# A change to a kernel

A Trainium2 kernel in Tile for eight cores. Each change is traced through the code before it is run; then its result is given, and at the end why.

## The inputs

From the reference program:

~~~python
kernel_name = 'mk_macaron_d1_jaxref_r8_f6351e'
~~~

The reference program's inputs, by name, type and shape, before any split over the cores:

~~~text
L0_attn_x: bfloat16 [32, 256, 128]
L0_attn_W_in: bfloat16 [128, 512]
L0_attn_b_in: bfloat16 [512]
L0_attn_conv_w: bfloat16 [256, 1, 4]
L0_attn_conv_b: bfloat16 [256]
L0_attn_W_xp: bfloat16 [256, 32]
L0_attn_b_xp: bfloat16 [32]
L0_attn_W_dt: bfloat16 [256, 256]
L0_attn_b_dt: bfloat16 [256]
L0_attn_A_log: bfloat16 [256, 16]
L0_attn_D_skip: bfloat16 [256]
L0_attn_W_out: bfloat16 [256, 128]
L0_attn_b_out: bfloat16 [128]
L0_attn_alpha: bfloat16 [128]
L0_attn_beta: bfloat16 [128]
L0_ffn_Wg: bfloat16 [128, 8]
L0_ffn_W1: bfloat16 [8, 128, 176]
L0_ffn_W2: bfloat16 [8, 128, 176]
L0_ffn_W3: bfloat16 [8, 176, 128]
L0_ffn_Ws1: bfloat16 [128, 352]
L0_ffn_Ws2: bfloat16 [128, 352]
L0_ffn_Ws3: bfloat16 [352, 128]
~~~

## The kernel

This version passes the check below.

~~~python
import contextlib
import concourse.bass as bass
from concourse import mybir
AF = mybir.ActivationFunctionType
ALU = mybir.AluOpType
AX = mybir.AxisListType
BF = mybir.dt.bfloat16
F32 = mybir.dt.float32
C = 128
E = 8
H = 176
HS = 352
HE = E * H
HT = HE + HS
NJ = 14
DI = 256
NS = 16
HALF = 512
QTR = 256
GROUPS = [list(range(8))]
ORDER = [11, 12, 13] + list(range(11))
def input_shard_spec():
    return {"L0_attn_x": (("core_a", "core_b", "hbm"), None, None)}
def _pieces():
    out = []
    for j in range(11):
        lo, hi = j * 128, (j + 1) * 128
        es = [e for e in range(E) if e * H < hi and (e + 1) * H > lo]
        out.append([(e, max(lo, e * H), min(hi, (e + 1) * H)) for e in es])
    return out
def _run(*gens):
    live = [[g, n] for g, n in gens]
    while live:
        for it in list(live):
            for _ in range(it[1]):
                try:
                    next(it[0])
                except StopIteration:
                    live.remove(it)
                    break
def kernel(tc, ins, outs):
    nc = tc.nc
    out = outs[0]
    I = {k.replace("L0_attn_", "").replace("L0_ffn_", "f_"): v for k, v in ins.items()}
    pieces = _pieces()
    ctx = contextlib.ExitStack()
    with ctx:
        K = ctx.enter_context(tc.sbuf_pool(name="const", bufs=1))
        W = ctx.enter_context(tc.sbuf_pool(name="work", bufs=2))
        PS = ctx.enter_context(tc.psum_pool(name="ps", bufs=4))
        def bank(tag, bufs):
            return lambda name: PS.tile([128, HALF], F32, name=name, tag=tag, bufs=bufs)
        mmtile, xtile, acctile, smtile = bank("mm", 3), bank("x", 2), bank("acc", 2), bank("sm", 1)
        urgent = tc.high_priority
        xtm = K.tile([128, 4, 2, C], BF, name="xtm")
        xv = I["x"][:, :, :].rearrange("b (k p) c -> k b p c", p=2)
        for h in range(2):
            nc.sync.dma_start(out=xtm[:, 2 * h:2 * h + 2], in_=xv[:, 2 * h:2 * h + 2])
        wg = K.tile([128, E], BF, name="wg")
        w1 = K.tile([128, HT], BF, name="w1")
        w2 = K.tile([128, HT], BF, name="w2")
        w3 = K.tile([128, NJ, C], BF, name="w3")
        alog = K.tile([128, 2, NS], BF, name="alog")
        nc.scalar.dma_start(out=alog[:], in_=I["A_log"][:, :].rearrange("(k p) s -> p k s", p=128))
        nc.sync.dma_start(out=w1[:, HE:], in_=I["f_Ws1"][:, :])
        nc.sync.dma_start(out=w2[:, HE:], in_=I["f_Ws2"][:, :])
        nc.sync.dma_start(out=wg[:], in_=I["f_Wg"][:, :])
        nc.sync.dma_start(out=w2[:, :HE].rearrange("c (e h) -> c e h", e=E),
                          in_=I["f_W2"][:, :, :].rearrange("e c h -> c e h"))
        nc.sync.dma_start(out=w1[:, :HE].rearrange("c (e h) -> c e h", e=E),
                          in_=I["f_W1"][:, :, :].rearrange("e c h -> c e h"))
        nc.sync.dma_start(out=w3[:, 11:13, :], in_=I["f_Ws3"][0:256, :].rearrange("(j p) c -> p j c", p=128))
        nc.sync.dma_start(out=w3[:96, 13, :], in_=I["f_Ws3"][256:352, :])
        nc.sync.dma_start(out=w3[:, :11, :],
                          in_=I["f_W3"][:, :, :].rearrange("e h c -> (e h) c").rearrange("(j p) c -> p j c", p=128))
        ident = K.tile([128, 128], BF, name="ident")
        identf = K.tile([128, 128], F32, name="identf")
        pexp = K.tile([128, 8], F32, name="pexp")
        ones = K.tile([1, HALF], BF, name="ones")
        wgf = K.tile([128, E], F32, name="wgf")
        warm = K.tile([1, 8], F32, name="warm")
        acol = K.tile([128, 2, NS], F32, name="acol")
        nc.scalar.activation(acol[:], alog[:], AF.Exp)
        nc.vector.tensor_scalar(acol[:], acol[:], -1.0, None, ALU.mult)
        nc.scalar.activation(warm[:, 0:1], acol[0:1, 0, 0:1], AF.Silu)
        wsrc = K.tile([128, HALF], BF, name="wsrc")
        nc.vector.memset(wsrc[:], 0.0)
        heat = mmtile("heat")
        for n in range(12):
            nc.tensor.matmul(heat[:], lhsT=wsrc[:, :128], rhs=wsrc[:], start=n == 0, stop=n == 11)
        nc.vector.memset(pexp[:, 0:4], -0.5)
        nc.vector.memset(pexp[:, 4:8], 0.5)
        nc.vector.memset(identf[:], 1.0)
        nc.gpsimd.affine_select(out=identf[:], in_=identf[:], pattern=[[1, 128]], compare_op=ALU.is_equal,
                                fill=0.0, base=0, channel_multiplier=-1)
        nc.vector.tensor_copy(ident[:], identf[:])
        nc.vector.memset(ones[:], 1.0)
        bpieces = [(j, p) for j in range(11) if len(pieces[j]) > 1 for p in pieces[j]]
        w2p = K.tile([128, len(bpieces), 128], BF, name="w2p")
        w2lhs = {}
        for i, (j, (e, lo, hi)) in enumerate(bpieces):
            w2lhs[j, e] = w2p[:, i, :]
        for j in range(11):
            if len(pieces[j]) == 1:
                w2lhs[j, pieces[j][0][0]] = w2[:, j * 128:(j + 1) * 128]
        def build_w2p():
            nc.gpsimd.memset(w2p[:], 0.0)
            nc.vector.tensor_copy(wgf[:], wg[:])
            yield
            for i, (j, (e, lo, hi)) in enumerate(bpieces):
                nc.gpsimd.tensor_copy(w2p[:, i, lo - j * 128:hi - j * 128], w2[:, lo:hi])
                if i % 4 == 3:
                    yield
        def scale_w3():
            nc.vector.tensor_scalar(w3[:, 11:13, :], w3[:, 11:13, :], 0.5, None, ALU.mult)
            nc.vector.tensor_scalar(w3[:96, 13, :], w3[:96, 13, :], 0.5, None, ALU.mult)
            nc.vector.tensor_scalar(w3[:, :11, :], w3[:, :11, :], 0.5, None, ALU.mult)
        M = {}
        def mamba_consts():
            win = K.tile([128, 2 * DI], BF, name="win")
            nc.sync.dma_start(out=win[:], in_=I["W_in"][:, :])
            cwT = K.tile([4, DI], BF, name="cwT")
            nc.gpsimd.dma_start(out=cwT[:], in_=I["conv_w"][:, 0, :].rearrange("d k -> k d"))
            bin4 = K.tile([4, DI], BF, name="bin4")
            nc.sync.dma_start(out=bin4[:], in_=I["b_in"][None, 0:DI].to_broadcast((4, DI)))
            rows = K.tile([8, 128], BF, name="rows")
            for r, ap in ((0, I["b_in"][DI:2 * DI]), (2, I["conv_b"][:]), (4, I["b_dt"][:]), (6, I["D_skip"][:])):
                nc.sync.dma_start(out=rows[r:r + 2, :], in_=ap.rearrange("(k p) -> k p", p=128))
            ab = K.tile([128, 2, C], BF, name="ab")
            nc.sync.dma_start(out=ab[:, 0, :], in_=I["alpha"][None, :].to_broadcast((128, C)))
            nc.sync.dma_start(out=ab[:, 1, :], in_=I["beta"][None, :].to_broadcast((128, C)))
            wxp = K.tile([128, 2, 2 * NS], BF, name="wxp")
            nc.sync.dma_start(out=wxp[:], in_=I["W_xp"][:, :].rearrange("(k p) d -> p k d", p=128))
            wdt = K.tile([128, 2, DI], BF, name="wdt")
            nc.sync.dma_start(out=wdt[:], in_=I["W_dt"][:, :].rearrange("(k p) d -> p k d", p=128))
            bxp = K.tile([1, 2 * NS], BF, name="bxp")
            nc.sync.dma_start(out=bxp[:], in_=I["b_xp"][None, :])
            wout = K.tile([128, 2, C], BF, name="wout")
            nc.sync.dma_start(out=wout[:], in_=I["W_out"][:, :].rearrange("(k p) d -> p k d", p=128))
            bout = K.tile([1, C], BF, name="bout")
            nc.sync.dma_start(out=bout[:], in_=I["b_out"][None, :])
            yield
            cmask = K.tile([4, 2, 2, 128], BF, name="cmask")
            nc.gpsimd.memset(cmask[:], 1.0)
            nc.gpsimd.affine_select(out=cmask[:], in_=cmask[:], pattern=[[1, 2], [0, 2], [2, 128]],
                                    compare_op=ALU.is_ge, fill=0.0, base=-3, channel_multiplier=1)
            yield
            cps = smtile("cps")
            nc.tensor.matmul(cps[:, 0:8], lhsT=rows[:, :], rhs=ident[:8, :8], start=True, stop=True)
            cols = K.tile([128, 8], F32, name="cols")
            nc.vector.tensor_copy(cols[:], cps[:, 0:8])
            dD = K.tile([128, 2, 128], BF, name="dD")
            for k in range(2):
                nc.vector.tensor_scalar(dD[:, k, :], ident[:], cols[:, 6 + k:7 + k], None, ALU.mult)
            yield
            wk = K.tile([128, 4, DI], BF, name="wk")
            for k in range(4):
                cwb = smtile("cwb")
                nc.tensor.matmul(cwb[:, :DI], lhsT=ident[:4, k:k + 1].to_broadcast((4, 128)), rhs=cwT[:], start=True, stop=True)
                nc.vector.tensor_tensor(wk[:, k, :], cwb[:, :DI], win[:, :DI], ALU.mult)
                yield
            cwb4 = K.tile([4, DI], BF, name="cwb4")
            nc.vector.tensor_tensor(cwb4[:], cwT[:], bin4[:], ALU.mult)
            M.update(win=win, wk=wk, cwb4=cwb4, cmask=cmask, cols=cols, dD=dD, wxp=wxp, wdt=wdt, bxp=bxp,
                     wout=wout, bout=bout, ab=ab)
            yield
        def token_stats(src, mamba):
            bn = W.tile([128, 4, 6], F32, name="bn")
            mv = W.tile([128, 4, 2], F32, name="mv", bufs=3)
            for t in range(4):
                nc.vector.bn_stats(out=bn[:, t, :], in_=src[t])
            for t in range(4):
                nc.vector.bn_aggr(out=mv[:, t, :], in_=bn[:, t, :])
            rs = W.tile([128, 4], F32, name="rs", bufs=3)
            if mamba:
                nc.vector.tensor_scalar(rs[:], mv[:, :, 1], 128.0 / 127.0, None, ALU.mult)
                nc.gpsimd.tensor_tensor(rs[:], rs[:], pexp[:, 4:8], ALU.pow)
            else:
                nc.vector.tensor_scalar(rs[:], mv[:, :, 1], 1e-5, None, ALU.add)
                nc.gpsimd.tensor_tensor(rs[:], rs[:], pexp[:, 0:4], ALU.pow)
            return mv, rs
        def normalize(dst, src):
            with urgent():
                mv, rs = token_stats(src, False)
            yield
            with urgent():
                for t in range(4):
                    nc.vector.tensor_scalar(dst[:, t, :], src[t], mv[:, t, 0:1], rs[:, t:t + 1],
                                            ALU.subtract, ALU.mult)
        def ln_ffn(h, f):
            s = st[h]
            src = ([xtm[:, 2 * h + b, p, :] for p in range(2) for b in range(2)] if f == 0 else
                   [s["x2"][:, t, :] for t in range(4)])
            xnt = W.tile([128, 4, C], F32, name="xnt", bufs=1)
            yield from normalize(xnt, src)
            with urgent():
                tp = smtile("tp")
                for t in range(4):
                    nc.tensor.matmul(tp[:, t * 128:(t + 1) * 128], lhsT=xnt[:, t, :], rhs=identf[:], start=True, stop=True)
                xn = W.tile([128, HALF], BF, name="xn")
                xnf = W.tile([128, HALF], F32, name="xnf", bufs=1)
                nc.vector.tensor_copy(xn[:], tp[:])
                nc.scalar.activation(xnf[:], tp[:], AF.Copy)
            s["f%d" % f] = {"xn": xn, "xnf": xnf}
            yield
        def router(h, f):
            xnf = st[h]["f%d" % f]["xnf"]
            with urgent():
                lg = smtile("lg")
                for t in range(4):
                    nc.tensor.matmul(lg[:, t * E:(t + 1) * E], lhsT=xnf[:, t * 128:(t + 1) * 128], rhs=wgf[:],
                                     start=True, stop=True)
                L = W.tile([128, 4, E], F32, name="L")
                nc.vector.tensor_copy(L[:], lg[:, :4 * E].rearrange("p (t e) -> p t e", e=E))
                mx = W.tile([128, 4, E], F32, name="mx")
                for t in range(4):
                    nc.vector.max(mx[:, t, :], L[:, t, :])
                sm = W.tile([128, 4, 1], F32, name="sm")
                nc.vector.tensor_tensor(sm[:], mx[:, :, 0:1], mx[:, :, 1:2], ALU.add)
                dl = W.tile([128, 4, E], F32, name="dl")
                nc.vector.scalar_tensor_tensor(dl[:], L[:], 2.0, sm[:].to_broadcast((128, 4, E)), ALU.mult, ALU.subtract)
                th = W.tile([128, 4, E], F32, name="th")
                nc.scalar.activation(th[:], dl[:], AF.Tanh, scale=0.5)
                mk = W.tile([128, 4, E], F32, name="mk")
                nc.vector.tensor_tensor(mk[:], L[:], mx[:, :, 1:2].to_broadcast((128, 4, E)), ALU.is_ge)
                nc.vector.tensor_scalar(th[:], th[:], 1.0, 0.5, ALU.add, ALU.mult)
                wt = W.tile([128, 4, E], BF, name="wt")
                nc.vector.tensor_tensor(wt[:], th[:], mk[:], ALU.mult)
            yield
            with urgent():
                wtp = smtile("wtp")
                for t in range(4):
                    nc.tensor.matmul(wtp[:E, t * 128:(t + 1) * 128], lhsT=wt[:, t, :], rhs=ident[:], start=True, stop=True)
                wts = W.tile([E, HALF], BF, name="wts")
                nc.scalar.activation(wts[:], wtp[:E, :], AF.Copy)
            st[h]["f%d" % f]["wts"] = wts
            yield
        def gated(h, f, gate):
            res = st[h]["f%d" % f]
            xn, wts = res["xn"][:], res["wts"]
            xe = W.tile([128, E, HALF], BF, name="xe", tag="b8", bufs=4)
            res["xe"] = xe
            if gate != "pe":
                wd = nc.dram_tensor("wdram_%d%d" % (f, h), [E, HALF], BF)
                nc.sync.dma_start(out=wd[:, :], in_=wts[:])
                wbc = W.tile([128, E, HALF], BF, name="wbc", tag="b8", bufs=4)
                nc.sync.dma_start(out=wbc[:], in_=wd[None, :, :].to_broadcast((128, E, HALF)))
                yield
                eng, step = (nc.gpsimd, 2) if gate == "pool" else (nc.vector, 4)
                for e0 in range(0, E, step):
                    eng.tensor_tensor(xe[:, e0:e0 + step, :], wbc[:, e0:e0 + step, :],
                                      xn[:, None, :].to_broadcast((128, step, HALF)), ALU.mult)
                    yield
            else:
                for e in range(E):
                    wb = mmtile("wb")
                    nc.tensor.matmul(wb[:], lhsT=ident[:E, e:e + 1].to_broadcast((E, 128)), rhs=wts[:], start=True, stop=True)
                    nc.vector.tensor_tensor(xe[:, e, :], wb[:], xn, ALU.mult)
                    yield
        st = [dict() for _ in range(2)]
        def ffn(h, f):
            s = st[h]
            res = s["f%d" % f]
            xn = res["xn"][:]
            hid = res.get("hid")
            if hid is None:
                hid = W.tile([128, NJ, HALF], BF, name="hid", tag="b16", bufs=2)
            o = acctile("fo")
            if f == 0:
                for t, (p, b) in enumerate(((0, 0), (0, 1), (1, 0), (1, 1))):
                    nc.tensor.matmul(o[:, t * 128:(t + 1) * 128], lhsT=ident[:], rhs=xtm[:, 2 * h + b, p, :],
                                     start=t == 0, stop=False)
            pend = []
            def w3mm(i, j):
                m = 96 if j == 13 else 128
                for t in range(4):
                    nc.tensor.matmul(o[:, t * 128:(t + 1) * 128], lhsT=hid[:m, j, t * 128:(t + 1) * 128],
                                     rhs=w3[:m, j, :], start=f == 1 and i == 0 and t == 0,
                                     stop=i == NJ - 1 and t == 3)
            for i, j in enumerate(ORDER):
                m = 96 if j == 13 else 128
                a1 = mmtile("a1")
                nc.tensor.matmul(a1[:m, :], lhsT=w1[:, j * 128:j * 128 + m], rhs=xn, start=True, stop=True)
                sil = W.tile([128, HALF], F32, name="sil", bufs=3)
                nc.scalar.activation(sil[:m, :], a1[:m, :], AF.Silu)
                a2 = xtile("a2")
                if j >= 11:
                    nc.tensor.matmul(a2[:m, :], lhsT=w2[:, j * 128:j * 128 + m], rhs=xn, start=True, stop=True)
                else:
                    ps = pieces[j]
                    for n, (e, lo, hi) in enumerate(ps):
                        nc.tensor.matmul(a2[:], lhsT=w2lhs[j, e], rhs=res["xe"][:, e, :],
                                         start=n == 0, stop=n == len(ps) - 1)
                nc.vector.tensor_tensor(hid[:m, j, :], a2[:m, :], sil[:m, :], ALU.mult)
                if f == 0 and h == 0 and i == 2:
                    scale_w3()
                pend.append((i, j))
                if len(pend) > 3:
                    w3mm(*pend.pop(0))
                yield
            while pend:
                w3mm(*pend.pop(0))
            if f == 0:
                s["x1"] = K.tile([128, 4, C], F32, name="x1_%d" % h)
                nc.scalar.activation(s["x1"][:], o[:].rearrange("q (t c) -> q t c", t=4), AF.Copy)
            else:
                nc.vector.tensor_tensor(mine[:, h], o[:].rearrange("q (p b c) -> q b p c", p=2, b=2),
                                        s["x2"][:].rearrange("q (p b) c -> q b p c", p=2), ALU.add)
            yield
        def mamba_pre1(h):
            s = st[h]
            cols = M["cols"]
            xn2 = K.tile([128, 2, 2, 130], BF, name="xn2_%d" % h)
            nc.gpsimd.memset(xn2[:, :, :, 0:2], 0.0)
            xt2 = K.tile([128, 4, C], BF, name="xt2_%d" % h)
            yield from normalize(xt2, [s["x1"][:, t, :] for t in range(4)])
            s["xt2"] = xt2
            x1b = K.tile([128, 4, C], F32, name="x1b_%d" % h)
            nc.vector.tensor_tensor(x1b[:], s["x1"][:], M["ab"][:, 1:2, :].to_broadcast((128, 4, C)), ALU.add)
            s["x1b"] = x1b
            with urgent():
                tp = smtile("tp")
                for t in range(4):
                    nc.tensor.matmul(tp[:, t * 128:(t + 1) * 128], lhsT=xt2[:, t, :], rhs=ident[:], start=True, stop=True)
                nc.scalar.activation(xn2[:].rearrange("c p b k -> c (p b) k")[:, :, 2:],
                                     tp[:].rearrange("c (a k) -> c a k", a=4), AF.Copy)
            yield
            s["xn2"] = xn2
            s["xc"], s["sz"] = [], []
            for k in range(2):
                cp = acctile("cp")
                ks = slice(k * 128, (k + 1) * 128)
                nc.tensor.matmul(cp[:], lhsT=M["cwb4"][:, ks], rhs=M["cmask"][:], start=True, stop=False)
                for p in range(2):
                    for tap in range(4):
                        sh = p - 3 + tap
                        pp, ko = sh % 2, sh // 2
                        nc.tensor.matmul(cp[:, p * 256:(p + 1) * 256], lhsT=M["wk"][:, tap, ks],
                                         rhs=xn2[:, pp, :, 2 + ko:130 + ko], start=False, stop=p == 1 and tap == 3)
                xc = K.tile([128, HALF], BF, name="xc%d%d" % (h, k))
                nc.scalar.activation(xc[:], cp[:], AF.Silu, bias=cols[:, 2 + k:3 + k])
                s["xc"].append(xc)
                yield
            yield from bc_part(h)
            for k in range(2):
                zp = acctile("zp")
                nc.tensor.matmul(zp[:], lhsT=M["win"][:, DI + k * 128:DI + (k + 1) * 128],
                                 rhs=xn2[:, :, :, 2:130], start=True, stop=True)
                sz = K.tile([128, HALF], BF, name="sz%d%d" % (h, k))
                nc.scalar.activation(sz[:], zp[:], AF.Silu, bias=cols[:, k:k + 1])
                s["sz"].append(sz)
                yield
        def mamba_pre2(h):
            s = st[h]
            cols, xc = M["cols"], s["xc"]
            s["D3"], s["u"], s["uT"] = [], [], []
            for k in range(2):
                dp = acctile("dp")
                for kk in range(2):
                    nc.tensor.matmul(dp[:], lhsT=M["wdt"][:, kk, k * 128:(k + 1) * 128], rhs=xc[kk][:],
                                     start=kk == 0, stop=kk == 1)
                D3 = W.tile([128, 3, QTR], F32, name="D3", bufs=4)
                nc.scalar.activation(D3[:, 0:2, :], dp[:].rearrange("d (p q) -> d p q", p=2), AF.Softplus,
                                     bias=cols[:, 4 + k:5 + k])
                nc.vector.tensor_tensor(D3[:, 2, :], D3[:, 0, :], D3[:, 1, :], ALU.add)
                u = W.tile([128, HALF], BF, name="u", bufs=4)
                nc.vector.tensor_tensor(u[:], D3[:, 0:2, :].rearrange("d p q -> d (p q)"), xc[k][:], ALU.mult)
                uT = W.tile([128, 4, 128], BF, name="uT", bufs=4)
                nc.sync.dma_start_transpose(out=uT[:], in_=u[:])
                nc.vector.memset(D3[:].rearrange("d j (b k) -> d j b k", b=2)[:, 0:3:2, :, 0:1], 1e30)
                s["D3"].append(D3)
                s["u"].append(u)
                s["uT"].append(uT)
                yield
        def bc_part(h):
            s = st[h]
            xc = s["xc"]
            bt = smtile("bt")
            nc.tensor.matmul(bt[:NS, :QTR], lhsT=M["bxp"][:, :NS], rhs=ones[:, :QTR], start=True, stop=False)
            for kk in range(2):
                nc.tensor.matmul(bt[:NS, :QTR], lhsT=M["wxp"][:, kk, :NS], rhs=xc[kk][:, :QTR], start=False, stop=kk == 1)
            bts = W.tile([NS, QTR], BF, name="bts")
            nc.vector.tensor_copy(bts[:], bt[:NS, :QTR])
            bd = nc.dram_tensor("bdram%d" % h, [NS, QTR], BF)
            nc.sync.dma_start(out=bd[:, :], in_=bts[:])
            bbc = W.tile([128, NS, QTR], BF, name="bbc", tag="b8", bufs=4)
            nc.sync.dma_start(out=bbc[:], in_=bd[None, :, :].to_broadcast((128, NS, QTR)))
            s["bbc"] = bbc
            yield
            bc = smtile("bc")
            for t in range(4):
                o = bc[:, t * 32:(t + 1) * 32]
                nc.tensor.matmul(o, lhsT=ones[:, :128], rhs=M["bxp"][:], start=True, stop=False)
                for kk in range(2):
                    nc.tensor.matmul(o, lhsT=xc[kk][:, t * 128:(t + 1) * 128], rhs=M["wxp"][:, kk, :],
                                     start=False, stop=kk == 1)
            bcs = W.tile([128, 4, 32], BF, name="bcs")
            nc.vector.tensor_copy(bcs[:], bc[:, :128].rearrange("p (t s) -> p t s", s=32))
            gp = W.tile([128, 2, NS], F32, name="gp")
            nc.vector.tensor_tensor(gp[:], bcs[:, 0:2, 0:NS], bcs[:, 0:2, NS:], ALU.mult)
            g = W.tile([128, 2], F32, name="g")
            nc.vector.tensor_reduce(g[:], gp[:], AX.X, ALU.add)
            yield
            dgB = W.tile([128, 2, NS, 128], BF, name="dgB", tag="b8", bufs=4)
            dgC = W.tile([128, 4, NS, 128], BF, name="dgC", tag="b16", bufs=2)
            dgG = W.tile([128, 2, 128], BF, name="dgG")
            s.update(dgB=dgB, dgC=dgC, dgG=dgG)
            s["bcs"] = bcs
            nc.gpsimd.affine_select(out=dgG[:], in_=g[:, :, None].to_broadcast((128, 2, 128)),
                                    pattern=[[0, 2], [1, 128]], compare_op=ALU.is_equal,
                                    fill=0.0, base=0, channel_multiplier=-1)
            yield
            if h == 0:
                for q in range(4):
                    yield from diags(h, "B", 4 * q, 4 * q + 4)
                    yield from diags(h, "C", 4 * q, 4 * q + 4)
        def diags(h, which, s0, s1):
            s = st[h]
            n = s1 - s0
            o = 0 if which == "B" else NS
            for t in range(2 if which == "B" else 4):
                src = s["bcs"][:, (2 + t) if which == "B" else t, o + s0:o + s1]
                nc.gpsimd.affine_select(out=s["dg" + which][:, t, s0:s1, :],
                                        in_=src[:, :, None].to_broadcast((128, n, 128)),
                                        pattern=[[0, n], [1, 128]], compare_op=ALU.is_equal,
                                        fill=0.0, base=0, channel_multiplier=-1)
            yield
        def scan_main(h):
            s = st[h]
            yz = W.tile([128, 2, HALF], BF, name="yz", bufs=1)
            s["yz"] = yz
            ys = {}
            def y_mm(k, q, HTt, TTt):
                y = ys[k]
                for i in range(4):
                    sidx = q * 4 + i
                    for t in range(2):
                        nc.tensor.matmul(y[:, t * 128:(t + 1) * 128], lhsT=TTt[:, i * 2 + t, :],
                                         rhs=s["dgC"][:, t, sidx, :], start=False, stop=False)
                    for t in range(2):
                        nc.tensor.matmul(y[:, 256 + t * 128:256 + (t + 1) * 128], lhsT=HTt[:, i * 2 + t, :],
                                         rhs=s["dgC"][:, 2 + t, sidx, :], start=False, stop=sidx == NS - 1 and t == 1)
                if q == 3:
                    nc.vector.tensor_tensor(yz[:, k, :], y[:], s["sz"][k][:], ALU.mult)
            def produce(k, q):
                u, uT = s["u"][k], s["uT"][k]
                q4 = slice(q * 4, q * 4 + 4)
                be = W.tile([128, 4, QTR], BF, name="be")
                nc.gpsimd.tensor_tensor(be[:], s["bbc"][:, q4, :],
                                        u[:, None, :QTR].to_broadcast((128, 4, QTR)), ALU.mult)
                aoe = W.tile([128, 4, 2, QTR], BF, name="aoe", bufs=3)
                a2 = W.tile([128, 4, QTR], F32, name="a2t", bufs=3)
                for i in range(4):
                    nc.scalar.activation(aoe[:, i, :, :].rearrange("d p q -> d (p q)"), dd[k][0][:], AF.Exp,
                                         scale=acol[:, k, q * 4 + i:q * 4 + i + 1])
                for i in range(4):
                    nc.scalar.activation(a2[:, i, :], dd[k][1][:, :QTR], AF.Exp, scale=acol[:, k, q * 4 + i:q * 4 + i + 1])
                c = W.tile([128, 4, QTR], BF, name="c")
                nc.vector.tensor_tensor(c[:], aoe[:, :, 1, :], be[:], ALU.mult)
                S = []
                for i in range(0, 4, 2):
                    Si = mmtile("S")
                    nc.tensor.matmul(Si[:], lhsT=ident[:], rhs=c[:, i:i + 2, :], start=True, stop=False)
                    for t in range(2):
                        nc.tensor.matmul(Si[:].rearrange("d (s b k) -> d s b k", s=2, b=2)[:, :, t, :],
                                         lhsT=uT[:, 2 + t, :],
                                         rhs=s["dgB"][:, t, q * 4 + i:q * 4 + i + 2, :], start=False, stop=t == 1)
                    S.append(Si)
                return aoe, a2, S
            def consume(k, q, aoe, a2, S):
                hh = W.tile([128, 2 + 4 * QTR], BF, name="hh")
                nc.vector.memset(hh[:, 0:2], 0.0)
                for i in range(0, 4, 2):
                    nc.vector.tensor_tensor_scan(hh[:, 1 + i * QTR:1 + (i + 2) * QTR],
                                                 a2[:, i:i + 2, :].rearrange("d s q -> d (s q)"), S[i // 2][:], 0.0,
                                                 ALU.mult, ALU.add)
                tt = W.tile([128, 4, QTR], BF, name="tt")
                nc.vector.tensor_tensor(tt[:], aoe[:, :, 0, :], hh[:, 0:4 * QTR].rearrange("d (s q) -> d s q", s=4),
                                        ALU.mult)
                HTt = W.tile([128, 8, 128], BF, name="HTt")
                nc.sync.dma_start_transpose(out=HTt[:], in_=hh[:, 1:1 + 4 * QTR])
                TTt = W.tile([128, 8, 128], BF, name="TTt")
                nc.sync.dma_start_transpose(out=TTt[:], in_=tt[:].rearrange("d s q -> d (s q)"))
                return k, q, HTt, TTt
            made, moved, dd = [], [], {}
            for n in range(8):
                k, q = divmod(n, 4)
                if q == 0:
                    D3 = s["D3"][k]
                    dd[k] = xtile("d01"), xtile("d2")
                    nc.scalar.activation(dd[k][0][:], D3[:, 0:2, :].rearrange("d p q -> d (p q)"), AF.Copy)
                    nc.scalar.activation(dd[k][1][:, :QTR], D3[:, 2, :], AF.Copy)
                    y = ys[k] = acctile("y")
                    nc.tensor.matmul(y[:], lhsT=M["dD"][:, k, :], rhs=s["xc"][k][:], start=True, stop=False)
                    for t in range(2):
                        nc.tensor.matmul(y[:, t * 128:(t + 1) * 128], lhsT=s["uT"][k][:, t, :],
                                         rhs=s["dgG"][:, t, :], start=False, stop=False)
                made.append((k, q) + produce(k, q))
                yield
                if len(made) > 1:
                    moved.append(consume(*made.pop(0)))
                if len(moved) > 1:
                    y_mm(*moved.pop(0))
                if h == 0 and n >= 3:
                    yield from diags(1, *(("B", 0, 8), ("B", 8, 16), ("C", 0, 4), ("C", 4, 8), ("C", 8, 12))[n - 3])
                if h == 1 and n == 0:
                    yield from diags(1, "C", 12, 16)
                yield
            moved.append(consume(*made.pop(0)))
            yield
            while moved:
                y_mm(*moved.pop(0))
                yield
        def mamba_post(h):
            s = st[h]
            with urgent():
                r = smtile("r")
                for t in range(4):
                    ts = slice(t * 128, (t + 1) * 128)
                    nc.tensor.matmul(r[:, ts], lhsT=ident[:], rhs=s["xt2"][:, t, :], start=t == 0, stop=False)
                    nc.tensor.matmul(r[:, ts], lhsT=ones[:, :128], rhs=M["bout"][:], start=False, stop=False)
                    for k in range(2):
                        nc.tensor.matmul(r[:, ts], lhsT=s["yz"][:, k, ts], rhs=M["wout"][:, k, :], start=False,
                                         stop=k == 1 and t == 3)
            yield
            with urgent():
                mv, rs = token_stats([r[:, t * 128:(t + 1) * 128] for t in range(4)], True)
                x2 = s["x1"]
                for t in range(4):
                    nc.vector.scalar_tensor_tensor(x2[:, t, :], r[:, t * 128:(t + 1) * 128], mv[:, t, 0:1], M["ab"][:, 0, :],
                                                   ALU.subtract, ALU.mult)
            yield
            with urgent():
                nc.vector.tensor_scalar(rs[:], rs[:], 1e-6, None, ALU.add)
                nc.vector.reciprocal(rs[:], rs[:])
                for t in range(4):
                    nc.vector.scalar_tensor_tensor(x2[:, t, :], x2[:, t, :], rs[:, t:t + 1], s["x1b"][:, t, :],
                                                   ALU.mult, ALU.add)
                s["x2"] = x2
            yield
        mine = K.tile([128, 2, 2, 2, C], BF, name="mine")
        def chain(*gs):
            for g in gs:
                yield from g
        f0 = ffn(0, 0)
        w2g = build_w2p()
        next(w2g)
        _run((ln_ffn(0, 0), 1))
        for _ in range(3):
            next(f0)
        _run((router(0, 0), 1), (w2g, 1))
        h1 = chain(ln_ffn(1, 0), router(1, 0), gated(1, 0, "pool"))
        _run((gated(0, 0, "pe"), 1), (f0, 1), (h1, 1))
        _run((f0, 1), (h1, 1), (mamba_consts(), 1))
        _run((ffn(1, 0), 2), (mamba_pre1(0), 1))
        _run((mamba_pre2(0), 1), (mamba_pre1(1), 1))
        _run((mamba_pre2(1), 1))
        _run((scan_main(0), 1))
        _run((scan_main(1), 1), (chain(mamba_post(0), ln_ffn(0, 1), router(0, 1), gated(0, 1, "dve")), 1))
        _run((ffn(0, 1), 1), (chain(mamba_post(1), ln_ffn(1, 1), router(1, 1)), 1))
        every = W.tile([128, 2, 8, HALF], BF, name="every", tag="b16", bufs=2)
        with tc.collective(replica_groups=GROUPS, shared_outs=[every[:]], sems=2) as cc:
            def send(h):
                return cc.remote_dma_broadcast_einops(every[:, h], mine[:, h].rearrange("q b p c -> q (b p c)"),
                                                      remote_sem=cc.sems[h], repeat="R p f -> S p R f")
            def store(h, inc):
                cc.wait_inc(cc.sems[h], inc, acquire=[every[:, h]])
                for b in range(2):
                    eng = (nc.sync, nc.scalar)[b]
                    eng.dma_start(out=out[:, :, :].rearrange("(r x) (k p) c -> x k r (p c)", r=8, p=2)[2 * h + b],
                                  in_=every[:, h].rearrange("q r (b f) -> q b r f", b=2)[:, b])
            inc0 = send(0)
            _run((gated(1, 1, "pe"), 1), (ffn(1, 1), 1))
            inc1 = send(1)
            store(0, inc0)
            store(1, inc1)
~~~

## The check

Each version is built for the chip and then run in the instruction-level simulator with its race detector on. The run must end, and the outputs must be finite and agree with the reference within bounds. A version can fail by a data race, a semaphore race, a deadlock, NaN or inf, wrong values, a read of memory that it has not written, or a refusal by the build. The simulator fills memory that was never written with NaN and refuses most reads of bytes that still belong to an earlier tile. Tile gives a tile its slot at its first write; tiles of one tag take their slots in the order in which the code first writes them, while other ready work may be reordered; a deadlock over slots is found when the kernel is built.

## Change 1, to the kernel above

~~~diff
--- before.py
+++ after.py
@@ -50,8 +50,12 @@
         PS = ctx.enter_context(tc.psum_pool(name="ps", bufs=4))
         def bank(tag, bufs):
             return lambda name: PS.tile([128, HALF], F32, name=name, tag=tag, bufs=bufs)
-        mmtile, xtile, acctile, smtile = bank("mm", 3), bank("x", 2), bank("acc", 2), bank("sm", 1)
-        urgent = tc.high_priority
+        mmtile, xtile, acctile, smtile = bank("mm", 3), bank("x", 2), bank("acc", 1), bank("sm", 2)
+        def urgent(on=True):
+            return tc.high_priority() if on else contextlib.nullcontext()
+        NOSYNC = mybir.DependencyInfo(mybir.DependencyClass.NoSync, mybir.DependencyReason.DATA)
+        def after(later, earlier):
+            tc.add_manual_dep(later.ins, earlier.ins.name, NOSYNC, reason="engine order")
         xtm = K.tile([128, 4, 2, C], BF, name="xtm")
         xv = I["x"][:, :, :].rearrange("b (k p) c -> k b p c", p=2)
         for h in range(2):
@@ -85,15 +89,19 @@
         nc.scalar.activation(warm[:, 0:1], acol[0:1, 0, 0:1], AF.Silu)
         wsrc = K.tile([128, HALF], BF, name="wsrc")
         nc.vector.memset(wsrc[:], 0.0)
-        heat = mmtile("heat")
-        for n in range(12):
-            nc.tensor.matmul(heat[:], lhsT=wsrc[:, :128], rhs=wsrc[:], start=n == 0, stop=n == 11)
+        heat = smtile("heat")
+        def keep_warm(n):
+            for _ in range(n):
+                nc.tensor.matmul(heat[:], lhsT=wsrc[:, :128], rhs=wsrc[:], start=True, stop=True)
+        keep_warm(14)
         nc.vector.memset(pexp[:, 0:4], -0.5)
         nc.vector.memset(pexp[:, 4:8], 0.5)
         nc.vector.memset(identf[:], 1.0)
         nc.gpsimd.affine_select(out=identf[:], in_=identf[:], pattern=[[1, 128]], compare_op=ALU.is_equal,
                                 fill=0.0, base=0, channel_multiplier=-1)
         nc.vector.tensor_copy(ident[:], identf[:])
+        ident2 = K.tile([128, 128], BF, name="ident2")
+        nc.vector.tensor_scalar(ident2[:], identf[:], 2.0, None, ALU.mult)
         nc.vector.memset(ones[:], 1.0)
         bpieces = [(j, p) for j in range(11) if len(pieces[j]) > 1 for p in pieces[j]]
         w2p = K.tile([128, len(bpieces), 128], BF, name="w2p")
@@ -111,10 +119,6 @@
                 nc.gpsimd.tensor_copy(w2p[:, i, lo - j * 128:hi - j * 128], w2[:, lo:hi])
                 if i % 4 == 3:
                     yield
-        def scale_w3():
-            nc.vector.tensor_scalar(w3[:, 11:13, :], w3[:, 11:13, :], 0.5, None, ALU.mult)
-            nc.vector.tensor_scalar(w3[:96, 13, :], w3[:96, 13, :], 0.5, None, ALU.mult)
-            nc.vector.tensor_scalar(w3[:, :11, :], w3[:, :11, :], 0.5, None, ALU.mult)
         M = {}
         def mamba_consts():
             win = K.tile([128, 2 * DI], BF, name="win")
@@ -149,6 +153,9 @@
             nc.tensor.matmul(cps[:, 0:8], lhsT=rows[:, :], rhs=ident[:8, :8], start=True, stop=True)
             cols = K.tile([128, 8], F32, name="cols")
             nc.vector.tensor_copy(cols[:], cps[:, 0:8])
+            hcols = K.tile([128, 4], F32, name="hcols")
+            nc.vector.tensor_scalar(hcols[:], cols[:, 0:4], 0.5, None, ALU.mult)
+            M["hcols"] = hcols
             dD = K.tile([128, 2, 128], BF, name="dD")
             for k in range(2):
                 nc.vector.tensor_scalar(dD[:, k, :], ident[:], cols[:, 6 + k:7 + k], None, ALU.mult)
@@ -179,21 +186,21 @@
                 nc.vector.tensor_scalar(rs[:], mv[:, :, 1], 1e-5, None, ALU.add)
                 nc.gpsimd.tensor_tensor(rs[:], rs[:], pexp[:, 0:4], ALU.pow)
             return mv, rs
-        def normalize(dst, src):
-            with urgent():
+        def normalize(dst, src, hot=True):
+            with urgent(hot):
                 mv, rs = token_stats(src, False)
             yield
-            with urgent():
+            with urgent(hot):
                 for t in range(4):
                     nc.vector.tensor_scalar(dst[:, t, :], src[t], mv[:, t, 0:1], rs[:, t:t + 1],
                                             ALU.subtract, ALU.mult)
-        def ln_ffn(h, f):
+        def ln_ffn(h, f, hot=True):
             s = st[h]
             src = ([xtm[:, 2 * h + b, p, :] for p in range(2) for b in range(2)] if f == 0 else
                    [s["x2"][:, t, :] for t in range(4)])
             xnt = W.tile([128, 4, C], F32, name="xnt", bufs=1)
-            yield from normalize(xnt, src)
-            with urgent():
+            yield from normalize(xnt, src, hot)
+            with urgent(hot):
                 tp = smtile("tp")
                 for t in range(4):
                     nc.tensor.matmul(tp[:, t * 128:(t + 1) * 128], lhsT=xnt[:, t, :], rhs=identf[:], start=True, stop=True)
@@ -203,9 +210,9 @@
                 nc.scalar.activation(xnf[:], tp[:], AF.Copy)
             s["f%d" % f] = {"xn": xn, "xnf": xnf}
             yield
-        def router(h, f):
+        def router(h, f, hot=True):
             xnf = st[h]["f%d" % f]["xnf"]
-            with urgent():
+            with urgent(hot):
                 lg = smtile("lg")
                 for t in range(4):
                     nc.tensor.matmul(lg[:, t * E:(t + 1) * E], lhsT=xnf[:, t * 128:(t + 1) * 128], rhs=wgf[:],
@@ -227,7 +234,7 @@
                 wt = W.tile([128, 4, E], BF, name="wt")
                 nc.vector.tensor_tensor(wt[:], th[:], mk[:], ALU.mult)
             yield
-            with urgent():
+            with urgent(hot):
                 wtp = smtile("wtp")
                 for t in range(4):
                     nc.tensor.matmul(wtp[:E, t * 128:(t + 1) * 128], lhsT=wt[:, t, :], rhs=ident[:], start=True, stop=True)
@@ -268,7 +275,7 @@
             o = acctile("fo")
             if f == 0:
                 for t, (p, b) in enumerate(((0, 0), (0, 1), (1, 0), (1, 1))):
-                    nc.tensor.matmul(o[:, t * 128:(t + 1) * 128], lhsT=ident[:], rhs=xtm[:, 2 * h + b, p, :],
+                    nc.tensor.matmul(o[:, t * 128:(t + 1) * 128], lhsT=ident2[:], rhs=xtm[:, 2 * h + b, p, :],
                                      start=t == 0, stop=False)
             pend = []
             def w3mm(i, j):
@@ -292,8 +299,6 @@
                         nc.tensor.matmul(a2[:], lhsT=w2lhs[j, e], rhs=res["xe"][:, e, :],
                                          start=n == 0, stop=n == len(ps) - 1)
                 nc.vector.tensor_tensor(hid[:m, j, :], a2[:m, :], sil[:m, :], ALU.mult)
-                if f == 0 and h == 0 and i == 2:
-                    scale_w3()
                 pend.append((i, j))
                 if len(pend) > 3:
                     w3mm(*pend.pop(0))
@@ -302,14 +307,23 @@
                 w3mm(*pend.pop(0))
             if f == 0:
                 s["x1"] = K.tile([128, 4, C], F32, name="x1_%d" % h)
-                nc.scalar.activation(s["x1"][:], o[:].rearrange("q (t c) -> q t c", t=4), AF.Copy)
+                nc.scalar.activation(s["x1"][:], o[:].rearrange("q (t c) -> q t c", t=4), AF.Copy,
+                                     scale=0.5)
             else:
-                nc.vector.tensor_tensor(mine[:, h], o[:].rearrange("q (p b c) -> q b p c", p=2, b=2),
-                                        s["x2"][:].rearrange("q (p b) c -> q b p c", p=2), ALU.add)
-            yield
+                nc.vector.scalar_tensor_tensor(mine[:, h], o[:].rearrange("q (p b c) -> q b p c", p=2, b=2), 0.5,
+                                               s["x2"][:].rearrange("q (p b) c -> q b p c", p=2), ALU.mult, ALU.add)
+            yield
+        def biased_silu(h, dst, src, col):
+            bias = M["cols"][:, col:col + 1]
+            if h == 0:
+                nc.scalar.activation(dst[:], src[:], AF.Silu, bias=bias)
+                return
+            sg = W.tile([128, HALF], F32, name="sil", bufs=3)
+            nc.scalar.activation(sg[:], src[:], AF.Tanh, bias=M["hcols"][:, col:col + 1], scale=0.5)
+            nc.vector.tensor_scalar(sg[:], sg[:], 0.5, 0.5, ALU.mult, ALU.add)
+            nc.vector.scalar_tensor_tensor(dst[:], src[:], bias, sg[:], ALU.add, ALU.mult)
         def mamba_pre1(h):
             s = st[h]
-            cols = M["cols"]
             xn2 = K.tile([128, 2, 2, 130], BF, name="xn2_%d" % h)
             nc.gpsimd.memset(xn2[:, :, :, 0:2], 0.0)
             xt2 = K.tile([128, 4, C], BF, name="xt2_%d" % h)
@@ -328,7 +342,7 @@
             s["xn2"] = xn2
             s["xc"], s["sz"] = [], []
             for k in range(2):
-                cp = acctile("cp")
+                cp = smtile("cp")
                 ks = slice(k * 128, (k + 1) * 128)
                 nc.tensor.matmul(cp[:], lhsT=M["cwb4"][:, ks], rhs=M["cmask"][:], start=True, stop=False)
                 for p in range(2):
@@ -338,16 +352,16 @@
                         nc.tensor.matmul(cp[:, p * 256:(p + 1) * 256], lhsT=M["wk"][:, tap, ks],
                                          rhs=xn2[:, pp, :, 2 + ko:130 + ko], start=False, stop=p == 1 and tap == 3)
                 xc = K.tile([128, HALF], BF, name="xc%d%d" % (h, k))
-                nc.scalar.activation(xc[:], cp[:], AF.Silu, bias=cols[:, 2 + k:3 + k])
+                biased_silu(h, xc, cp, 2 + k)
                 s["xc"].append(xc)
                 yield
             yield from bc_part(h)
             for k in range(2):
-                zp = acctile("zp")
+                zp = smtile("zp")
                 nc.tensor.matmul(zp[:], lhsT=M["win"][:, DI + k * 128:DI + (k + 1) * 128],
                                  rhs=xn2[:, :, :, 2:130], start=True, stop=True)
                 sz = K.tile([128, HALF], BF, name="sz%d%d" % (h, k))
-                nc.scalar.activation(sz[:], zp[:], AF.Silu, bias=cols[:, k:k + 1])
+                biased_silu(h, sz, zp, k)
                 s["sz"].append(sz)
                 yield
         def mamba_pre2(h):
@@ -355,7 +369,7 @@
             cols, xc = M["cols"], s["xc"]
             s["D3"], s["u"], s["uT"] = [], [], []
             for k in range(2):
-                dp = acctile("dp")
+                dp = smtile("dp")
                 for kk in range(2):
                     nc.tensor.matmul(dp[:], lhsT=M["wdt"][:, kk, k * 128:(k + 1) * 128], rhs=xc[kk][:],
                                      start=kk == 0, stop=kk == 1)
@@ -411,9 +425,8 @@
                                     fill=0.0, base=0, channel_multiplier=-1)
             yield
             if h == 0:
-                for q in range(4):
-                    yield from diags(h, "B", 4 * q, 4 * q + 4)
-                    yield from diags(h, "C", 4 * q, 4 * q + 4)
+                for w, s0, s1 in (("B", 0, 8), ("B", 8, 16), ("C", 0, 4), ("C", 4, 8)):
+                    yield from diags(h, w, s0, s1)
         def diags(h, which, s0, s1):
             s = st[h]
             n = s1 - s0
@@ -456,7 +469,7 @@
                 for i in range(4):
                     nc.scalar.activation(a2[:, i, :], dd[k][1][:, :QTR], AF.Exp, scale=acol[:, k, q * 4 + i:q * 4 + i + 1])
                 c = W.tile([128, 4, QTR], BF, name="c")
-                nc.vector.tensor_tensor(c[:], aoe[:, :, 1, :], be[:], ALU.mult)
+                ci = nc.vector.tensor_tensor(c[:], aoe[:, :, 1, :], be[:], ALU.mult)
                 S = []
                 for i in range(0, 4, 2):
                     Si = mmtile("S")
@@ -466,14 +479,16 @@
                                          lhsT=uT[:, 2 + t, :],
                                          rhs=s["dgB"][:, t, q * 4 + i:q * 4 + i + 2, :], start=False, stop=t == 1)
                     S.append(Si)
-                return aoe, a2, S
-            def consume(k, q, aoe, a2, S):
+                return ci, aoe, a2, S
+            def consume(k, q, ci, aoe, a2, S):
                 hh = W.tile([128, 2 + 4 * QTR], BF, name="hh")
                 nc.vector.memset(hh[:, 0:2], 0.0)
                 for i in range(0, 4, 2):
-                    nc.vector.tensor_tensor_scan(hh[:, 1 + i * QTR:1 + (i + 2) * QTR],
+                    sc = nc.vector.tensor_tensor_scan(hh[:, 1 + i * QTR:1 + (i + 2) * QTR],
                                                  a2[:, i:i + 2, :].rearrange("d s q -> d (s q)"), S[i // 2][:], 0.0,
                                                  ALU.mult, ALU.add)
+                    if made:
+                        after(sc, made[0][2])
                 tt = W.tile([128, 4, QTR], BF, name="tt")
                 nc.vector.tensor_tensor(tt[:], aoe[:, :, 0, :], hh[:, 0:4 * QTR].rearrange("d (s q) -> d s q", s=4),
                                         ALU.mult)
@@ -501,10 +516,12 @@
                     moved.append(consume(*made.pop(0)))
                 if len(moved) > 1:
                     y_mm(*moved.pop(0))
-                if h == 0 and n >= 3:
-                    yield from diags(1, *(("B", 0, 8), ("B", 8, 16), ("C", 0, 4), ("C", 4, 8), ("C", 8, 12))[n - 3])
-                if h == 1 and n == 0:
-                    yield from diags(1, "C", 12, 16)
+                if h == 0 and n in (1, 2):
+                    yield from diags(0, "C", 4 + 4 * n, 8 + 4 * n)
+                if h == 0 and n >= 5:
+                    yield from diags(1, *(("B", 0, 8), ("B", 8, 16), ("C", 0, 4))[n - 5])
+                if h == 1 and n < 3:
+                    yield from diags(1, "C", 4 + 4 * n, 8 + 4 * n)
                 yield
             moved.append(consume(*made.pop(0)))
             yield
@@ -546,16 +563,19 @@
         w2g = build_w2p()
         next(w2g)
         _run((ln_ffn(0, 0), 1))
+        keep_warm(4)
         for _ in range(3):
             next(f0)
-        _run((router(0, 0), 1), (w2g, 1))
-        h1 = chain(ln_ffn(1, 0), router(1, 0), gated(1, 0, "pool"))
+        r0 = router(0, 0)
+        next(r0)
+        keep_warm(10)
+        _run((r0, 1), (w2g, 1))
+        h1 = chain(ln_ffn(1, 0, False), router(1, 0, False), gated(1, 0, "dve"))
         _run((gated(0, 0, "pe"), 1), (f0, 1), (h1, 1))
         _run((f0, 1), (h1, 1), (mamba_consts(), 1))
         _run((ffn(1, 0), 2), (mamba_pre1(0), 1))
-        _run((mamba_pre2(0), 1), (mamba_pre1(1), 1))
-        _run((mamba_pre2(1), 1))
-        _run((scan_main(0), 1))
+        _run((mamba_pre2(0), 1))
+        _run((scan_main(0), 1), (chain(mamba_pre1(1), mamba_pre2(1)), 1))
         _run((scan_main(1), 1), (chain(mamba_post(0), ln_ffn(0, 1), router(0, 1), gated(0, 1, "dve")), 1))
         _run((ffn(0, 1), 1), (chain(mamba_post(1), ln_ffn(1, 1), router(1, 1)), 1))
         every = W.tile([128, 2, 8, HALF], BF, name="every", tag="b16", bufs=2)
~~~

### Trace

1. Diff in order.
- PSUM: `acc` 2 to 1 bank, `sm` 1 to 2. `urgent` takes a flag. `after` adds a NoSync edge.
- `heat` moves from `mm` to `sm` and is rewritten later by `keep_warm`.
- New `ident2` (2I, bf16). `scale_w3` removed.
- New `hcols` [128,4].
- `normalize`, `ln_ffn` and `router` take `hot`.
- `fo` is seeded with `ident2`, and the 0.5 moves to the evacuation (ACT scale, or `scalar_tensor_tensor` into `mine`).
- `biased_silu` is new, with a tanh form for h=1 on the `sil` tag.
- `cp`, `zp`, `dp` move from `acc` to `sm`.
- `dgB`/`dgC` fill order changes. `ci` is carried through `made`.
- `gated(1,0)` goes to "dve". `mamba_pre1(1)` and `mamba_pre2(1)` interleave with `scan_main(0)`.

2. Banks: 3 + 2 + 1 + 2 = 8, each [128,512] fp32 = 2 KiB. The Trainium skill's PSUM page gives 8 banks of 2 KiB per partition, so all are used and none exceeded.

3. `heat` stays alive past later `sm` tiles. First writes in order: `heat`, `tp`, `lg`, `wtp`. `keep_warm(10)` runs after `lg` is first written. Does `lg` wait on something that waits on it? `tp` frees after the `xn` and `xnf` copies, so `lg` can take its slot. Were `lg` instead given `heat`'s slot, the ten matmuls need only `wsrc`, so they can run first. Neither way is a cycle. `heat` is never read; its matmuls have `start=True, stop=True` on one engine.

4. Scaling. `o` = 2x + W3·hid; `scale=0.5` gives x + 0.5·W3·hid. Before: x + (0.5·W3)·hid. For f=1 there is no seed: 0.5·o + x2. Both match, and 2.0 and 0.5 are exact in bf16. `ident2` is written from `identf` before `f0`'s first matmul.

5. Is the new `scalar_tensor_tensor` into `mine` legal? One PSUM input, one SBUF input, a bf16 SBUF output, an immediate 0.5. Both inputs are viewed "q b p c" from (p b c): free strides 128, 256, 1, so three free dims that do not merge. The replaced `tensor_tensor` had the same views. The skill's scalar-operand page says the three-3-D-pattern layout has no immediate, which raises the question of whether this instruction's own layout holds two 3-D sources. Its layout is not given, and the kernel's other uses have at most two free dims. This remains open as a build risk; no printed line shows a refusal.

6. `biased_silu`, h=1. `cols` columns: 0–1 `b_in` gate, 2–3 `conv_b`, 4–5 `b_dt`, 6–7 `D_skip`. Calls use col 2+k and k, inside `hcols`' four. tanh(0.5·x + 0.5·b), then 0.5·t + 0.5 = sigmoid(x+b), times (x+b): silu. The STT reads one PSUM tensor, one SBUF tensor and a [128,1] fp32 scalar, all one-dimensional. `sg` is named "sil" with the same shape and bufs=3; no ffn runs beside `mamba_pre1(1)`. `M["hcols"]` is set before `M.update`, and `mamba_consts` finishes first.

7. `acc` with one bank. `fo(0,0)` is evacuated at `f0`'s end, before `ffn(1,0)` starts; `fo(1,0)` before `scan_main(0)`. In the scan, `y` for k=0 is first written at n=0. Consume(0) is at n=1 and `y_mm` for q=0 at n=2, so `y_mm` lags by two: q=2 at n=4, q=3 at n=5. Yet `y` for k=1 is first written at n=4, earlier in the code than those two. Is that a deadlock? The k=1 seed matmul must wait until the `yz` read frees the bank. Work needed for that: consume(0,3), its transposes, and `y_mm` for q=2 and q=3, which write a tile that already owns its slot. None reads `y` of k=1, so the scheduler may place them ahead. The `mm` tag shows the same shape: two `S` per produce, four live against three slots before consume. There is no cycle, only a stall.

8. `after(sc, made[0][2])`. An entry is (k, q, ci, aoe, a2, S); index 2 is `ci`. The pop is evaluated before the call, so `made[0]` is production n+1, and the final call finds `made` empty and adds no edge. `made` is bound before the first call. Can ci(n+1) depend on scan n? It needs `be` (2 slots, freed by ci(n−1)), `aoe` (3 slots, freed by `tt` of n−2), `c` (2 slots, freed by the S matmuls of n−1). Those S matmuls need scans up to n−2, which wait at most on ci(n−1). Every edge goes back to older work. The second S of n+1 waits for scan n, after ci(n+1): consistent.

9. Diagonals, h=0. `bc_part` writes B 0–16 and C 0–8; the scan writes C 8–12 at n=1 and 12–16 at n=2. Reads: q=2 at n=4, q=3 at n=5. Written in time. For h=1: B 0–8, 8–16, C 0–4 at n=5,6,7 of `scan_main(0)`; C 4–8, 8–12, 12–16 at n=0,1,2 of `scan_main(1)`, where q=0 is read at n=2, q=1 at n=3, q=3 at n=5. All sixteen are covered.

10. Does `st[1]["bcs"]` exist when `diags(1,"B",0,8)` runs? Scan steps: n=0 takes 2, n=1 and n=2 take 3 each, n=3 and n=4 take 2 each, totalling 12; step 13 is produce at n=5, and step 14 calls diags. The chain: normalize 1, transpose 2, xc 3–4, `bbc` 5, `bcs` 6, dictionary update and `s["bcs"]` at 7. Seven precedes fourteen; the rest of the chain ends by step 11.

11. Shared tags. `b8` live in `scan_main(0)`: bbc0, dgB0, bbc1, dgB1 = four slots. `b16`: dgC0, dgC1 = two, after both earlier `hid`. D3, u and uT need two per half of four. `yz` bufs=1: its h=1 write waits for `mamba_post(0)`'s matmuls, which do not need it. `uT` transposes share the sync queue with the scan's transposes, so there is one transposing stream.

12. The `sm` users `cp`, `zp`, `dp` each end with their own ACT or DVE reads and need no later `sm` tile. `gated(1,0)` on "dve" uses the path that `gated(0,1)` already uses, with its own DRAM name. SBUF growth is `ident2` and `hcols`, under 1 KiB; the `sil` slots are reused.

13. Weighing. Values, coverage and slot order all close. The riskiest access is `y` for k=1 on the single `acc` bank, closed by `y_mm` writing only `ys[k]` of a tile already placed. What remains is the three-free-dim `scalar_tensor_tensor` into `mine`, a possible build refusal without a deciding line. The forecast is a pass.

Verdict before the run: it passes the check (chance of passing: 70 in 100).

### Result

The version was refused by the build.

~~~text
AssertionError: scalar_tensor_tensor: in0 lowers to [[512, 128], [128, 2], [256, 2], [1, 128]], which has 3 free dimensions of more than one element; the compiler back end takes at most two besides the partition dimension (contiguous dimensions merge: slice or rearrange the operand so that they do, or issue one scalar_tensor_tensor per outer index) (the compiler back end: "ScalarTensorTensor instruction requires 2D or 3D inputs")
~~~

## Trying a fix

Steps 5 and 13 found this fault: `in0` is the "q b p c" view of `o`, whose [128, 2], [256, 2], [1, 128] cannot merge. One `scalar_tensor_tensor` per `b` leaves [256, 2], [1, 128]; no other such instruction in the kernel has three free dimensions.

~~~diff
--- before.py
+++ after.py
@@ -311,6 +311,9 @@
                                      scale=0.5)
             else:
-                nc.vector.scalar_tensor_tensor(mine[:, h], o[:].rearrange("q (p b c) -> q b p c", p=2, b=2), 0.5,
-                                               s["x2"][:].rearrange("q (p b) c -> q b p c", p=2), ALU.mult, ALU.add)
+                for b in range(2):
+                    nc.vector.scalar_tensor_tensor(mine[:, h, b],
+                                                   o[:].rearrange("q (p b c) -> q b p c", p=2, b=2)[:, b], 0.5,
+                                                   s["x2"][:].rearrange("q (p b) c -> q b p c", p=2)[:, b],
+                                                   ALU.mult, ALU.add)
             yield
         def biased_silu(h, dst, src, col):
~~~

Each instruction now has two free dimensions on both inputs and a contiguous 256-element output. The two halves cover `mine[:, h]` once, and the send waits for both. No tile or byte is added. The refusal came while `ffn(0, 1)` was traced, before scheduling, so a fault in the manual edges or the single `acc` bank could still be hidden. The trace finds no cycle in either, which favours a pass. Chance of passing: 82 in 100.

The patched version passed the check.

The run confirms that splitting the add by `b` removes the refusal and that the rest of change 1, manual edges and single `acc` bank included, passes with it; no hunk was tested alone, and the patched version was not run on a chip. The patch cures the fault for the check. It gives up only the single instruction for the final add, now two. Slicing by `p` would also leave at most two free dimensions.

## Why change 1 failed

The message gives the rule: each tensor input of `scalar_tensor_tensor` may have at most two free dimensions of more than one element besides the partition, counted after contiguous ones merge. Before the change the same views went to `tensor_tensor`, which passed with them, so the limit came in with the new instruction. The views themselves were not changed.

On a chip. The build refuses this version, so no program exists and nothing reaches a chip.

The trace in hindsight. Step 5 reached the right line and noted that the kernel's other uses have at most two free dimensions. It then left the matter as "open as a build risk", and step 13 forecast a pass over it. What `tensor_tensor` accepted could not vouch for an instruction that carries two tensors and a scalar. The Trainium skill's page on scalar operands says that the layout of three 3-D patterns has no immediate, and the new call adds an immediate 0.5 to 3-D views. That was a pointer, not the rule itself, but it should have outweighed the absence of a printed refusal.

Step 8 holds: it counts the slots of `be`, `aoe` and `c` and finds no cycle. The patched version keeps those lines and passed.

To carry over. When an elementwise instruction is swapped for `scalar_tensor_tensor` on unchanged views, write out each operand's [step, count] list, merge what is contiguous, and require at most two free dimensions besides the partition.
